# A change to a kernel

A Trainium2 kernel in raw Bass. Each change is traced through the code before it is run; then its result is given, and at the end why.

## The inputs

From the reference program:

~~~python
kernel_name = 'mk_xattn_ffn_d1_seqx_r4_f5fc03'
~~~

The reference program's inputs, by name, type and shape:

~~~text
x: float32 [8, 256, 512]
ctx_2048: float32 [8, 256, 512]
L0_xattn_Wi: float32 [1536, 16]
L0_xattn_bi: float32 [16]
L0_xattn_Wf: float32 [1536, 16]
L0_xattn_bf: float32 [16]
L0_xattn_ln_scale: float32 [512]
L0_ffn_gate_up_packed: int32 [2816, 64]
L0_ffn_gate_up_scales: float16 [4, 2816]
L0_ffn_down_packed: int32 [512, 176]
L0_ffn_down_scales: float16 [11, 512]
~~~

## The kernel

This version passes the check below. Parts that the changes do not touch are left out, as marked.

~~~python
from contextlib import ExitStack
import concourse.bass as bass
from concourse import mybir
F32 = mybir.dt.float32
F16 = mybir.dt.float16
I32 = mybir.dt.int32
ALU = mybir.AluOpType
ACT = mybir.ActivationFunctionType
AX = mybir.AxisListType
P = 128
B, S, E, NH = 8, 256, 512, 16
DH = E // NH
PAIRS = B // 2
TT = 2 * S // P
KT = E // P
HG = P // DH
I = 1408
FT = I // P
GU = 2 * FT
NW = E // 8
DW = I // 8
BLKS = 2
UNITS = 2 * KT
PX = 1024.0
EPS_LN = 1e-5
EPS = 1e-6
FP4_SCALE = 16384.0
SIGN_MASK = 0x80008000 - (1 << 32)
MAGN_MASK = 0x0E000E00
VAR_MAX = 1e38
RSQRT_START = float(0x5F3759DF)
GROWS = DH + NH
SCORES_AT = tuple(2 * u + 1 for u in range(UNITS))
SCORES = {h: u for u, h in enumerate(SCORES_AT)}
EXPS = {h - 2: u for u, h in enumerate(SCORES_AT) if u}
MASKS = {0: 0, **EXPS}
VALUES = {h + 1: u for u, h in enumerate(SCORES_AT)}
READ_O = {h + 2: u for u, h in enumerate(SCORES_AT)}
ADD = {h + 2: u for u, h in enumerate(SCORES_AT)}
SPREAD = {SCORES_AT[1] + 3: 2, SCORES_AT[3] + 3: 3}
SQUARES = {SCORES_AT[-2] + 3: 0, SCORES_AT[-1] + 3: 1}
SPARE = 19
TURNS = (*range(KT, 2 * KT), *range(KT))
PARTS = ((0, 1), (2,), (3,))
BEFORE_TURNS, BEFORE_BACK = 5, 5
GU_PREP = {0: range(5), 1: range(5, 7), 2: range(7, 9), 3: range(9, FT)}
DN_PREP = {6: range(4), 7: range(4, 8), 8: range(8, FT)}
DN_WORDS_AT = 2
class Chain:
    def __init__(self, eng, sem):
        self.eng, self.sem, self.per, self.n, self.base = eng, sem, None, 0, 0
    def start(self, p):
        if self.per is None and self.n:
            self.per = self.n
        self.base = 0 if self.per is None else p * self.per
        self.n = 0
    def inc(self, ins):
        ins.then_inc(self.sem, 1)
        self.n += 1
    def wait(self):
        self.eng.wait_ge(self.sem, self.base + self.n)
    def link(self, ins):
        self.inc(ins)
        self.wait()
def xattn_ffn(nc, x, ctx, Wi, bi, Wf, bf, ln_scale, gu_packed, gu_scales, dn_packed, dn_scales, out):
    x_pairs = x.rearrange("(p b) (c q) d -> p q (b c) d", b=2, q=P)
    ctx_pairs = ctx.rearrange("(p b) (c q) d -> p q (b c) d", b=2, q=P)
    out_pairs = out.rearrange("(p b) (c q) d -> p q (b c) d", b=2, q=P)
    negm_dram = nc.dram_tensor("negm_dram", (2 * NH, S), F32, kind="Internal").ap()
    es = ExitStack()
    with es:
        def sb(name, shape, dt=F32):
            return es.enter_context(nc.sbuf_tensor(name, shape, dt))
        def sem(name):
            return es.enter_context(nc.semaphore(name))
        ident = sb("ident", [P, P])
        ident16 = sb("ident16", [P, P], F16)
        neghalf = sb("neghalf", [P, TT])
        bias_col = sb("bias_col", [GROWS, 1])
        ln_row = sb("ln_row", [P, E])
        w_gate = sb("w_gate", [P, 3 * KT, GROWS])
        gu_val = sb("gu_val", [P, GU, KT, P], F16)
        w_down = sb("w_down", [P, FT, E])
        gu_scale = sb("gu_scale", [P, KT * GU])
        dn_scale = sb("dn_scale", [P, FT * KT])
        sc_raw = sb("sc_raw", [KT * GU, P], F16)
        dsc_raw = sb("dsc_raw", [FT * KT, P], F16)
        x_sb = sb("x_sb", [P, TT, E])
        x_res = sb("x_res", [P, TT, E])
        ctx_sb = sb("ctx_sb", [P, TT, E])
        tok = sb("tok", [P, TT, NH, DH + 1])
        xT = sb("xT", [P, 2 * KT, TT * P])
        v_sb = sb("v_sb", [P, TT, NH, DH + 1])
        q_diag = sb("q_diag", [P, 2, HG, TT * P])
        negm = sb("negm", [P, 4, HG, S])
        dmat = sb("dmat", [P, 2, BLKS, HG, P])
        vw = sb("vw", [P, 2, HG, DH + 1])
        state = sb("state", [P, 2, HG, DH + 1])
        own_rows = sb("own_rows", [P, HG, DH + 1])
        later = sb("later", [P, 2, HG, DH + 1])
        decay = sb("decay", [P, 2, NH])
        yT = sb("yT", [P, 2, KT, TT * P], F16)
        ffn = sb("ffn", [P, 8, TT * P])
        th = sb("th", [P, 2, TT * P])
        hT = sb("hT", [P, FT, TT * P])
        gates = negm[0:NH, 0].rearrange("q h s -> q (h s)").rearrange("q (g s) -> q g s", g=2)
        am = negm[0:NH, 1].rearrange("q h s -> q (h s)").rearrange("q (g s) -> q g s", g=2)
        lf = negm[0:NH, 2:4].rearrange("q u h s -> q (u h s)").rearrange("q (g s) -> q g s", g=4)
        nm = sb("nm", [NH, TT * P])
        aT = sb("aT", [P, 2, 2 * NH])
        floor = sb("floor", [P, 2, 2, NH])
        bst = sb("bst", [P, 2, TT, 6])
        mv = sb("mv", [P, 2, TT, 2])
        vv = sb("vv", [P, 2, TT])
        rs = sb("rs", [P, 2, TT])
        rk = sb("rk", [P, TT])
        vmean = sb("vmean", [P, 2, TT * NH])
        hn = sb("hn", [P, 4, TT * NH])
        hr = sb("hr", [P, TT * NH])
        ssq = sb("ssq", [P, TT])
        ms = sb("ms", [P, TT])
        yr = sb("yr", [P, TT])
        gu_words = x_res[:].rearrange("p a b -> p (a b)").bitcast(I32)[:, 0:GU * NW].rearrange(
            "p (o w) -> p o w", o=GU)
        dn_words = th[:].rearrange("p a b -> p (a b)").bitcast(I32)[:, 0:KT * DW].rearrange(
            "p (o w) -> p o w", o=KT)
        bits = yT[:].rearrange("p a b c -> p (a b c)").bitcast(I32)
        gu_bits = hT[:].rearrange("p a b -> p (a b)").bitcast(I32).rearrange(
            "p (o w i) -> p o w i", o=GU, i=4)
        gu_fp4 = hT[:].rearrange("p a b -> p (a b)").bitcast(F16).rearrange(
            "p (o k) -> p o k", o=GU)
        dn_bits = ffn[:].rearrange("p a b -> p (a b)").bitcast(I32)[:, 0:KT * 4 * DW].rearrange(
            "p (o w i) -> p o w i", o=KT, i=4)
        dn_fp4 = ffn[:].rearrange("p a b -> p (a b)").bitcast(F16)[:, 0:KT * I].rearrange(
            "p (o g w i h) -> p o i g w h", o=KT, g=FT, i=4, h=2)
        dn_f32 = hT[:].rearrange("p a b -> p (a b)").rearrange("p (o k) -> p o k", o=KT)
        xg = ffn[:, 0:TT]
        yn = tok[:].rearrange("p a b c -> p a (b c)")[:, :, 0:E]
        osq = dmat[:].rearrange("p a b c d -> p (a b c d)")[:, 0:TT * E].rearrange(
            "p (g d) -> p g d", d=DH)
        pf = es.enter_context(nc.psum_tensor("pf", [P, 4, 512], F32))
        pq = es.enter_context(nc.psum_tensor("pq", [P, 3, 512], F32))
        po = es.enter_context(nc.psum_tensor("po", [P, 512], F32))
        pm = pq[:, 2]
        def spare(q, h):
            if isinstance(q, int) and q == PAIRS - 1:
                return h % 2 == 1
            return h == 0 or h % 2 == 1 and h >= SPARE
        def bank(q, h, g):
            if spare(q, h):
                return pq[:, g] if g < 3 else po[:]
            return pf[:, g]
        def bank_y(p, n):
            if isinstance(p, int) and p == 0:
                return pq[:, n % 2]
            return pq[:, 2] if n % 2 == 0 else po[:]
        s_const = sem("s_const")
        s_words = sem("s_words")
        s_x = sem("s_x")
        s_xg = sem("s_xg")
        s_ctx = sem("s_ctx")
        s_res = sem("s_res")
        s_nm = sem("s_nm")
        s_negm = [sem(f"s_negm{i}") for i in range(4)]
        s_out = sem("s_out")
        const_ready = sem("const_ready")
        wg_ready = sem("wg_ready")
        sc_done = sem("sc_done")
        sc_ready = sem("sc_ready")
        fp4_ready = sem("fp4_ready")
        gut_done = sem("gut_done")
        gut_read = sem("gut_read")
        dn32_ready = sem("dn32_ready")
        dnt_done = sem("dnt_done")
        dnt_read = sem("dnt_read")
        waits_taken = sem("waits_taken")
        dve_w = sem("dve_w")
        dve_g1 = sem("dve_g1")
        dve_g2 = sem("dve_g2")
        dve_p = sem("dve_p")
        act_g = sem("act_g")
        var1_ready = sem("var1_ready")
        rstd1_ready = sem("rstd1_ready")
        xn_ready = sem("xn_ready")
        vmean_ready = sem("vmean_ready")
        v_ready = sem("v_ready")
        xT_done = sem("xT_done")
        xT_read = sem("xT_read")
        g_done = sem("g_done")
        absf_ready = sem("absf_ready")
        softp_ready = sem("softp_ready")
        nm_ready = sem("nm_ready")
        am_ready = sem("am_ready")
        back_done = sem("back_done")
        aT_ready = sem("aT_ready")
        floor_ready = sem("floor_ready")
        qdiag_ready = sem("qdiag_ready")
        qk_done = sem("qk_done")
        vw_ready = sem("vw_ready")
        st_done = sem("st_done")
        state_ready = sem("state_ready")
        later_ready = sem("later_ready")
        o_whole = sem("o_whole")
        exp_done = sem("exp_done")
        mask_done = sem("mask_done")
        prod_done = sem("prod_done")
        pv_done = sem("pv_done")
# ... lines 208 to 231 left out
        def take_wait(eng):
            eng.sem_inc(waits_taken, 1)
        block = es.enter_context(nc.Block())
        @block.sync
        def _(sp):
            def load_ctx(p):
                if not (isinstance(p, int) and p == 0):
                    sp.wait_ge(st_done, UNITS * p)
                    take_wait(sp)
                    sp.wait_ge(xT_done, 2 * KT * p)
                    take_wait(sp)
                    sp.wait_ge(v_ready, TT * p)
                sp.dma_start(ctx_sb[:], ctx_pairs[p]).then_inc(s_ctx, 16)
            def load_xg(p, q):
                if q is not None:
                    sp.wait_ge(acc_ready, 4 * FT * q + 4 * FT)
                elif p > 0:
                    sp.wait_ge(dn32_ready, 4 * KT)
                sp.dma_start(xg, x_pairs[p]).then_inc(s_xg, 16)
            def load_x(p):
                sp.dma_start(x_sb[:], x_pairs[p]).then_inc(s_x, 16)
            def keep_residual(q):
                sp.wait_ge(yn_ready, q + 1)
                take_wait(sp)
                sp.wait_ge(x1_ready, 4 * q + 4)
                take_wait(sp)
                sp.dma_start(x_res[:], x_sb[:]).then_inc(s_res, 16)
                sp.wait_ge(s_res, 16 * q + 16)
                take_wait(sp)
# ... lines 261 to 273 left out
            def late_negm(p):
                for u in range(4, UNITS):
                    sp.wait_ge(exp_done, UNITS * p + u - 3)
                    load_units((u,))
            def load_units(units):
                for u in units:
                    hg, b = u // 2, u % 2
                    r = b * NH + hg * HG
                    sp.dma_start(negm[:, u % 4].rearrange("q h s -> q (h s)"),
                                 negm_dram[r:r + HG, :].rearrange("h s -> (h s)").partition_broadcast(P)
                                 ).then_inc(s_negm[u % 4], 16)
            def store(q, tiles):
                for tt in tiles:
                    sp.wait_ge(o_ready, TT * (q + 1) + tt + 1)
                    sp.dma_start(out_pairs[q][:, tt], x_res[:, tt]).then_inc(s_out, 16)
                if tt == TT - 1:
                    sp.wait_ge(s_out, 16 * TT * q + 16 * TT)
                    take_wait(sp)
            def iteration(p, q, n):
                if q is not None:
                    keep_residual(q)
                if p is not None:
                    load_x(p)
                    late_negm(p)
                    if q is None:
                        load_xg(n, q)
                    if n is not None:
                        load_ctx(n)
                if n is not None and q is not None:
                    load_xg(n, q)
                if q is not None:
                    store(q, range(2))
                if n is not None:
                    spread_negm(n)
                if q is not None:
                    store(q, range(2, TT))
            load_xg(0, None)
            load_ctx(0)
            for i, w in enumerate((Wi, Wf)):
                sp.dma_start(w_gate[:, :, i * DH:i * DH + NH], w.rearrange("(k q) h -> q k h", q=P)
                             ).then_inc(s_const, 16)
            for i, v in enumerate((bi, bf)):
# ... lines 316 to 330 left out
        def _(pool):
            def setup():
# ... lines 333 to 340 left out
                pool.memset(q_diag[:], 0.0).then_inc(const_ready, 1)
                pool.memset(w_gate[:, :, NH:DH], 0.0).then_inc(const_ready, 1)
                pool.memset(own_rows[:], float(DH) ** -0.5).then_inc(const_ready, 1)
                pool.wait_ge(const_ready, 8)
# ... lines 345 to 352 left out
            def rstd1(p):
                pool.wait_ge(var1_ready, p + 1)
                pool.tensor_tensor(rs[:, 0], vv[:, 0], neghalf[:, 0:TT], ALU.pow).then_inc(rstd1_ready, 1)
            def centre_v(p):
                pool.wait_ge(vmean_ready, p + 1)
                pool.wait_ge(s_ctx, 16 * p + 16)
                if not (isinstance(p, int) and p == 0):
                    pool.wait_ge(pv_done, UNITS * p)
                for tt in range(TT):
                    m = vmean[:, 1, tt * NH:(tt + 1) * NH].unsqueeze(2).to_broadcast([P, NH, DH])
                    pool.tensor_tensor(v_sb[:, tt, :, 0:DH],
                                       ctx_sb[:, tt].rearrange("q (h d) -> q h d", d=DH), m, ALU.add
                                       ).then_inc(v_ready, 1)
# ... lines 366 to 393 left out
            def norm2(p):
                pool.wait_ge(var2_ready, p + 1)
                pool.tensor_tensor(rs[:, 1], vv[:, 1], neghalf[:, 0:TT], ALU.pow).then_inc(rstd2_ready, 1)
            def sum_t(q, h):
                pool.wait_ge(t_ready, 4 * FT * q + 2 * h + 2)
                t = ffn[:, 2 * (h % 2)]
                pool.tensor_tensor(t, t, ffn[:, 2 * (h % 2) + 1], ALU.add).then_inc(tsum_ready, 1)
            def gated(q, j):
                pool.wait_ge(acc_ready, 4 * FT * q + 4 * j + 4)
                pool.wait_ge(gg_ready, FT * q + j + 1)
                pool.tensor_tensor(hT[:, j], ffn[:, 6 + j % 2], th[:, j % 2], ALU.mult
                                   ).then_inc(h_ready, 1)
            def down(q, part):
                pool.wait_ge(ms_ready, 3 * q + part + 1)
                c = slice(PARTS[part][0], PARTS[part][-1] + 1)
                pool.tensor_tensor(yr[:, c], ms[:, c], neghalf[:, c], ALU.pow).then_inc(yr_ready, 1)
            def iteration(p, q, n):
                for h in range(GU):
                    if q is not None:
                        sum_t(q, h)
                        if h % 2 == 1 and h > 1:
                            gated(q, h // 2 - 1)
                    if p is not None and h in MASKS:
                        mask(p, MASKS[h])
                    if q is None and h == 14:
                        rstd1(n)
                if q is None:
                    post(p)
                    norm2(p)
                    centre_v(n)
                    return
                if q is not None:
                    gated(q, FT - 1)
                if p is not None:
                    post(p)
                if n is not None:
                    rstd1(n)
                if p is not None:
                    norm2(p)
                if q is not None:
                    down(q, 0)
                if n is not None:
                    centre_v(n)
                if q is not None:
                    down(q, 1)
                    down(q, 2)
# ... lines 440 to 448 left out
        def _(act):
            chain = Chain(act, act_g)
            def read_xT(p, half):
                for m in range(half * KT, half * KT + KT):
                    n = TURNS[m]
                    act.wait_ge(xT_done, 2 * KT * p + m + 1)
                    if m == 0 and not (isinstance(p, int) and p == 0):
                        act.wait_ge(qdiag_ready, NH * p)
                        act.wait_ge(qk_done, BLKS * UNITS * p)
                        act.wait_ge(pv_done, UNITS * p)
                    act.activation(xT[:, n], pq[:, m % 2], ACT.Copy).then_inc(xT_read, 1)
            def softplus(p):
                chain.start(p)
                act.wait_ge(absf_ready, p + 1)
                chain.link(act.activation(lf[:, 1], lf[:, 0], ACT.Exp, scale=-1.0))
                act.activation(lf[:, 2], lf[:, 1], ACT.Ln, bias=1.0).then_inc(softp_ready, 1)
            def floors(p):
                act.wait_ge(aT_ready, p + 1)
                if not (isinstance(p, int) and p == 0):
                    act.wait_ge(hvar_ready, p)
                act.activation(floor[:].rearrange("q b c h -> q c b h"),
                               pm[:, 4 * NH:8 * NH].rearrange("q (c b h) -> q c b h", c=2, b=2),
                               ACT.Exp).then_inc(floor_ready, 1)
                act.activation(decay[:].rearrange("q b h -> q (b h)"), pm[:, 8 * NH:10 * NH], ACT.Exp
                               ).then_inc(floor_ready, 1)
            def exps(p, u):
                hg, b = u // 2, u % 2
                act.wait_ge(s_negm[u % 4], 32 * p + 16 * (u // 4) + 16)
                act.wait_ge(aT_ready, p + 1)
                if u >= 2:
                    act.wait_ge(pv_done, UNITS * p + u - 1)
                elif not (isinstance(p, int) and p == 0):
                    act.wait_ge(hvar_ready, p)
                for h in range(HG):
                    bh = b * NH + hg * HG + h
                    for c in range(BLKS):
                        last = act.activation(dmat[:, u % 2, c, h], negm[:, u % 4, h, c * P:(c + 1) * P],
                                              ACT.Exp, bias=aT[:, c, bh:bh + 1])
                last.then_inc(exp_done, 1)
            def read_o(p, u):
                hg, b = u // 2, u % 2
                act.wait_ge(pv_done, UNITS * p + u + 1)
                act.activation(tok[:, 2 * b:2 * b + 2, hg * HG:(hg + 1) * HG, :].rearrange(
                                   "q c h d -> q c (h d)"),
                               po[:, 0:2 * HG * (DH + 1)].rearrange("q (c n) -> q c n", c=2),
                               ACT.Copy).then_inc(o_read, 1)
            def squares(p, b):
                act.wait_ge(o_whole, UNITS * p + UNITS - 1 + b)
                act.wait_ge(pv_done, UNITS * p + UNITS - 1 + b)
                g = slice(b * 2 * NH, (b + 1) * 2 * NH)
                act.activation(osq[:, g], tok[:].rearrange("q t h d -> q (t h) d")[:, g, 0:DH], ACT.Square
                               ).then_inc(osq_ready, 1)
            def read_yT(p):
                for n in range(KT):
                    act.wait_ge(yT_done, KT * p + n + 1)
                    if n == 0 and not (isinstance(p, int) and p == 0):
                        act.wait_ge(pu_done, 8 * FT * p)
                    act.activation(yT[:, 0, n], bank_y(p, n), ACT.Copy).then_inc(yh_ready, 1)
            def scale_t(q, h):
                o = h // 2 + h % 2 * FT
                if h >= 2:
                    act.wait_ge(acc_ready, 4 * FT * q + 2 * h - 3)
                for g in range(2):
                    act.wait_ge(pu_done, 8 * FT * q + 4 * h + g + 1)
                    act.activation(ffn[:, 2 * (h % 2) + g], bank(q, h, g), ACT.Copy,
                                   scale=gu_scale[:, g * GU + o:g * GU + o + 1]).then_inc(t_ready, 1)
            def tanh(q, j):
                act.wait_ge(acc_ready, 4 * FT * q + 4 * j + 2)
                if j >= 2:
                    act.wait_ge(h_ready, FT * q + j - 1)
                act.activation(th[:, j % 2], ffn[:, 4 + j % 2], ACT.Tanh, scale=0.5).then_inc(th_ready, 1)
            def down(q, tt):
                act.wait_ge(dn_done, TT * q + tt + 1)
                if tt == 0:
                    act.wait_ge(h_ready, FT * q + FT)
                if tt > 0:
                    act.wait_ge(ss_ready, TT * q + tt)
                act.activation(th[:, 0], pf[:, tt], ACT.Square, accum_out=ssq[:, tt:tt + 1]
                               ).then_inc(ss_ready, 1)
            def read_scales():
                act.wait_ge(sc_done, 1)
                act.activation(gu_scale[:].rearrange("q (g w o) -> q g w o", g=KT, w=2)[:, :, 0],
                               pf[:, 0].bitcast(F16)[:, 0:KT * GU].rearrange(
                                   "q (g w o) -> q g w o", g=KT, w=2)[:, :, 0],
                               ACT.Copy, scale=1.0 / PX).then_inc(sc_ready, 1)
                act.activation(gu_scale[:].rearrange("q (g w o) -> q g w o", g=KT, w=2)[:, :, 1],
                               pf[:, 0].bitcast(F16)[:, 0:KT * GU].rearrange(
                                   "q (g w o) -> q g w o", g=KT, w=2)[:, :, 1],
                               ACT.Copy, scale=0.5 / PX).then_inc(sc_ready, 1)
                act.activation(dn_scale[:], pf[:, 1].bitcast(F16)[:, 0:FT * KT], ACT.Copy,
                               scale=FP4_SCALE).then_inc(sc_ready, 1)
            def prepare(j):
                for n in GU_PREP.get(j, ()):
                    act.wait_ge(gut_done, n + 1)
                    act.activation(gu_val[:, 2 * n:2 * n + 2].rearrange("q o g k -> q (o g k)"),
                                   pf[:, n % 4].bitcast(F16), ACT.Copy, scale=FP4_SCALE).then_inc(gut_read, 1)
                for n in DN_PREP.get(j, ()):
                    act.wait_ge(dnt_done, n + 1)
                    act.activation(w_down[:, n], pf[:, n % 4], ACT.Copy).then_inc(dnt_read, 1)
            def iteration(p, q, n):
                for h in range(GU):
                    if q is not None:
                        scale_t(q, h)
                    elif h % 2 == 0 and h > 0:
                        prepare(h // 2)
                    if p is not None and h in READ_O:
                        read_o(p, READ_O[h])
                    if q is not None:
                        if h % 2 == 0 and h > 0:
                            tanh(q, h // 2 - 1)
                    if p is not None:
                        if h in EXPS:
                            exps(p, EXPS[h])
                        if h in SQUARES:
                            squares(p, SQUARES[h])
                if q is not None:
                    tanh(q, FT - 1)
                if q is not None:
                    down(q, 0)
                    down(q, 1)
                if n is not None:
                    read_xT(n, 0)
                if p is not None and q is not None:
                    read_yT(p)
                if n is not None:
                    read_xT(n, 1)
                    softplus(n)
                if q is not None:
                    down(q, 2)
                if q is None:
                    read_yT(p)
                if n is not None:
                    floors(n)
                    exps(n, 0)
                if q is not None:
                    down(q, 3)
            read_xT(0, 0)
            read_xT(0, 1)
            read_scales()
            softplus(0)
            prepare(0)
            floors(0)
            exps(0, 0)
            iteration(0, None, 1)
            with act.Fori(1, PAIRS - 1) as p:
                iteration(p, p - 1, p + 1)
            iteration(PAIRS - 1, PAIRS - 2, None)
            iteration(None, PAIRS - 1, None)
        @block.tensor
        def _(pe):
            def turn_x(p, half):
                first = isinstance(p, int) and p <= 1
                for m in range(half * KT, half * KT + KT):
                    n = TURNS[m]
                    if m == 0:
                        pe.wait_ge(s_ctx, 16 * p + 16)
                        if not (isinstance(p, int) and p == 0):
                            pe.wait_ge(prod_done, BLKS * UNITS * p)
                            pe.wait_ge(later_ready, UNITS * p)
                        if not first:
                            pe.wait_ge(t_ready, 4 * FT * (p - 1))
                    if m == KT:
                        pe.wait_ge(xn_ready, p + 1)
                    if m >= 2:
                        pe.wait_ge(xT_read, 2 * KT * p + m - 1)
                    for tt in range(TT):
                        c = slice((n % KT) * P, (n % KT + 1) * P)
                        src = xg[:, tt, c] if n < KT else ctx_sb[:, tt, c]
                        last = pe.transpose(pq[:, m % 2, tt * P:(tt + 1) * P], src, ident[:])
                    last.then_inc(xT_done, 1)
            def gate_sums(p):
                pe.wait_ge(xT_read, 2 * KT * (p + 1))
                if isinstance(p, int) and p == 0:
                    pe.wait_ge(wg_ready, 1)
                elif not (isinstance(p, int) and p == 1):
                    pe.wait_ge(yh_ready, KT * p)
                    pe.wait_ge(yl_ready, KT * p)
                for k in range(2 * KT):
                    last = pe.matmul(pm[0:GROWS, :], w_gate[:, k], xT[:, k], start=(k == 0), stop=(k == 2 * KT - 1))
                last.then_inc(g_done, 1)
            def turn_back(p):
                pe.wait_ge(am_ready, 2 * p + 2)
                take_wait(pe)
                for w in range(2):
                    for c in range(2):
                        for b in range(2):
                            k = (2 * (2 * w + c) + b) * NH
                            last = pe.transpose(pm[:, k:k + NH], am[:, w, b * S + c * P:b * S + (c + 1) * P],
                                                ident[0:NH, 0:NH])
                for b in range(2):
                    last = pe.transpose(pm[:, (8 + b) * NH:(9 + b) * NH], lf[:, 0, b * S + P:(b + 1) * S],
                                        ident[0:NH, 0:NH])
                last.then_inc(back_done, 1)
            def scores(p, q, u):
                hg, b = u // 2, u % 2
                pe.wait_ge(qdiag_ready, NH * p + HG * (hg + 1))
                if u == 0:
                    pe.wait_ge(floor_ready, 2 * p + 2)
                for blk in range(BLKS):
                    if u > 0:
                        pe.wait_ge(prod_done, BLKS * UNITS * p + BLKS * (u - 1) + blk + 1)
                    elif q is not None:
                        pe.wait_ge(*((t_ready, 4 * FT * q + 1), (acc_ready, 4 * FT * q + 1))[blk])
                    t0 = b * S + blk * P
                    pe.matmul(pq[:, 2 * blk], xT[:, KT + hg, t0:t0 + P],
                              q_diag[:, hg % 2, :, t0:t0 + P], start=True, stop=True).then_inc(qk_done, 1)
            def state_sums(p, q, u):
                hg, b = u // 2, u % 2
                pe.wait_ge(vw_ready, UNITS * p + u + 1)
                if u > 0:
                    pe.wait_ge(later_ready, UNITS * p + u)
                elif q is not None:
                    pe.wait_ge(t_ready, 4 * FT * q + 2)
                pe.matmul(pq[:, 1, 0:HG * (DH + 1)], ctx_sb[:, 2 * b, hg * P:(hg + 1) * P],
                          vw[:, u % 2].rearrange("q h d -> q (h d)"), start=True, stop=True
                          ).then_inc(st_done, 1)
            def values(p, q, u):
                hg, b = u // 2, u % 2
                if u == 0 and q is not None:
                    pe.wait_ge(acc_ready, 4 * FT * q + 2)
                if u == 0:
                    pe.wait_ge(v_ready, TT * p + TT)
                if u > 0:
                    pe.wait_ge(o_read, UNITS * p + u)
                elif not (isinstance(p, int) and p == 0):
                    pe.wait_ge(o_read, UNITS * p)
                for s in range(2):
                    pe.wait_ge(prod_done, BLKS * UNITS * p + BLKS * u + 1 + s)
                    for h in range(HG):
                        pe.matmul(po[:, (s * HG + h) * (DH + 1):(s * HG + h + 1) * (DH + 1)],
                                  dmat[:, u % 2, s, h], v_sb[:, 2 * b + s, hg * HG + h],
                                  start=True, stop=True)
                pe.wait_ge(state_ready, UNITS * p + u + 1)
                pe.matmul(pq[:, 1, HG * (DH + 1):2 * HG * (DH + 1)], xT[:, hg, b * S + P:(b + 1) * S],
                          state[:, u % 2].rearrange("q h d -> q (h d)"), start=True, stop=True
                          ).then_inc(pv_done, 1)
            def turn_y(p):
                pe.wait_ge(yn_ready, p + 1)
                if isinstance(p, int) and p == 0:
                    pe.wait_ge(xT_read, 2 * KT * 2)
                else:
                    pe.wait_ge(prod_done, BLKS * UNITS * (p + 1))
                    pe.wait_ge(o_read, UNITS * (p + 1))
                    pe.wait_ge(acc_ready, 4 * FT * p)
                for n in range(KT):
                    if n >= 2:
                        pe.wait_ge(yh_ready, KT * p + n - 1)
                        pe.wait_ge(yl_ready, KT * p + n - 1)
                    for tt in range(TT):
                        last = pe.transpose(bank_y(p, n)[:, tt * P:(tt + 1) * P],
                                            yn[:, tt, n * P:(n + 1) * P], ident[:])
                    last.then_inc(yT_done, 1)
            def ffn_up(q, h):
                if h == 0:
                    pe.wait_ge(yh_ready, KT * q + KT)
                    pe.wait_ge(yl_ready, KT * q + KT)
                prev = h - 1 if h and spare(q, h - 1) == spare(q, h) else h - 2
                if spare(q, h) and h == 0:
                    pe.wait_ge(xT_read, 2 * KT * (q + 2))
                    pe.wait_ge(floor_ready, 2 * (q + 2))
                    pe.wait_ge(o_read, UNITS * (q + 1))
                elif spare(q, h) and (prev < 0 or not spare(q, prev)):
                    pairs = PAIRS if isinstance(q, int) and q == PAIRS - 1 else q + 2
                    pe.wait_ge(prod_done, BLKS * UNITS * pairs)
                    pe.wait_ge(later_ready, UNITS * pairs)
                    pe.wait_ge(o_read, UNITS * pairs)
                for g in range(KT):
                    if spare(q, h) and (prev < 0 or not spare(q, prev)):
                        pass
                    elif prev < 0 or spare(q, prev) != spare(q, h):
                        pe.wait_ge(o_ready, TT * q + g + 1)
                    elif g < 2:
                        pe.wait_ge(t_ready, 4 * FT * q + 2 * prev + 1 + g)
                    else:
                        pe.wait_ge(acc_ready, 4 * FT * q + 2 * prev - 1 + g)
                    for part in range(2):
                        last = pe.matmul(bank(q, h, g), gu_val[:, h // 2 + h % 2 * FT, g], yT[:, part, g],
                                         start=(part == 0), stop=(part == 1))
                    last.then_inc(pu_done, 1)
            def down(q, tt, js):
                if tt == 0 and js[0] == 0:
                    pe.wait_ge(t_ready, 4 * FT * (q + 1) - 2)
                if tt == 2 and js[0] == 0:
                    pe.wait_ge(acc_ready, 4 * FT * (q + 1) - 2)
                for j in js:
                    if tt == 0:
                        pe.wait_ge(h_ready, FT * q + j + 1)
                    last = pe.matmul(pf[:, tt], hT[:, j, tt * P:(tt + 1) * P], w_down[:, j],
                                     start=(j == 0), stop=(j == FT - 1))
                if js[-1] == FT - 1:
                    last.then_inc(dn_done, 1)
            def prepare(j):
                if j == 0:
                    pe.wait_ge(const_ready, 6)
                    pe.wait_ge(s_const, 16 * 7)
                    pe.transpose(pf[:, 0].bitcast(F16)[:, 0:KT * GU], sc_raw[:], ident16[0:KT * GU, 0:KT * GU])
                    pe.transpose(pf[:, 1].bitcast(F16)[:, 0:FT * KT], dsc_raw[:],
                                 ident16[0:FT * KT, 0:FT * KT]).then_inc(sc_done, 1)
                for n in GU_PREP.get(j, ()):
                    if n == 0:
                        pe.wait_ge(sc_ready, 3)
                    pe.wait_ge(fp4_ready, 1 if 2 * n + 1 < FT else 2)
                    if n >= 4:
                        pe.wait_ge(gut_read, n - 3)
                    for o in range(2):
                        for g in range(KT):
                            k = (o * KT + g) * P
                            last = pe.transpose(
                                pf[:, n % 4].bitcast(F16)[:, k:k + P],
                                gu_fp4[:, 2 * n + o, g * P:(g + 1) * P],
                                ident16[:])
                    last.then_inc(gut_done, 1)
                for n in DN_PREP.get(j, ()):
                    if n == 0:
                        pe.wait_ge(dn32_ready, 4 * KT)
                        pe.wait_ge(gut_read, FT)
                    if n >= 4:
                        pe.wait_ge(dnt_read, n - 3)
                    for o in range(KT):
                        last = pe.transpose(
                            pf[:, n % 4, o * P:(o + 1) * P],
                            dn_f32[:, o, n * P:(n + 1) * P],
                            ident[:])
                    last.then_inc(dnt_done, 1)
            def iteration(p, q, n):
                for h in range(GU):
                    if q is not None:
                        ffn_up(q, h)
                    elif h % 2 == 0 and h > 0:
                        prepare(h // 2)
                    if p is not None:
                        if q is None and h in VALUES and VALUES[h] + 1 < UNITS:
                            scores(p, q, VALUES[h] + 1)
                        if h in VALUES:
                            values(p, q, VALUES[h])
                            if q is None and VALUES[h] + 1 < UNITS:
                                state_sums(p, q, VALUES[h] + 1)
                        if h in SCORES and (q is not None or SCORES[h] == 0):
                            scores(p, q, SCORES[h])
                            state_sums(p, q, SCORES[h])
                if q is not None:
                    down(q, 0, range(FT))
                    down(q, 1, range(FT))
                    down(q, 2, range(BEFORE_TURNS))
                if n is not None:
                    turn_x(n, 0)
                if p is not None and q is not None:
                    turn_y(p)
                if n is not None:
                    turn_x(n, 1)
                    gate_sums(n)
                if q is not None:
                    down(q, 2, range(BEFORE_TURNS, FT))
                    down(q, 3, range(BEFORE_BACK))
                if q is None:
                    turn_y(p)
                if n is not None:
                    turn_back(n)
                if q is not None:
                    down(q, 3, range(BEFORE_BACK, FT))
# ... lines 809 to 821 left out
        def _(dve):
            g1, g2, po_steps = Chain(dve, dve_g1), Chain(dve, dve_g2), Chain(dve, dve_p)
            def stats(chain, src, k, tt):
                chain.link(dve.bn_stats(bst[:, k, tt], src))
                take_wait(dve)
                chain.inc(dve.bn_aggr(mv[:, k, tt], bst[:, k, tt]))
            def norm1_sums(p, tiles=range(TT)):
                if tiles[0] == 0:
                    g1.start(p)
                    dve.wait_ge(s_xg, 16 * p + 16)
                for tt in tiles:
                    stats(g1, xg[:, tt], 0, tt)
                if tiles[-1] < TT - 1:
                    return
                g1.wait()
                dve.tensor_scalar(vv[:, 0], mv[:, 0, :, 1], EPS_LN, None, ALU.add).then_inc(var1_ready, 1)
            def norm1(p):
                dve.wait_ge(rstd1_ready, p + 1)
                for tt in range(TT):
                    last = dve.tensor_scalar(xg[:, tt], xg[:, tt], mv[:, 0, tt, 0:1], rs[:, 0, tt:tt + 1],
                                             ALU.subtract, ALU.mult)
                last.then_inc(xn_ready, 1)
            def v_means(p):
                dve.wait_ge(s_ctx, 16 * p + 16)
                g1.link(dve.tensor_reduce(vmean[:, 0], ctx_sb[:].rearrange("q t (h d) -> q (t h) d", d=DH),
                                       AX.X, ALU.add))
                dve.tensor_scalar(vmean[:, 1], vmean[:, 0], -1.0 / DH, None, ALU.mult).then_inc(vmean_ready, 1)
            def spread_q(p, hg):
                dve.wait_ge(xT_read, 2 * KT * p + KT + hg + 1)
                if isinstance(p, int) and p == 0 and hg == 0:
                    dve.wait_ge(const_ready, 10)
                if hg >= 2:
                    dve.wait_ge(qk_done, BLKS * (UNITS * p + 2 * (hg - 1)))
                for h in range(HG):
                    r = slice(h * DH, (h + 1) * DH)
                    dve.tensor_copy(q_diag[r, hg % 2, h], xT[r, hg]).then_inc(qdiag_ready, 1)
            def gate_rows(p):
                g2.start(p)
                dve.wait_ge(g_done, p + 1)
                if isinstance(p, int) and p == 0:
                    dve.wait_ge(s_const, 16 * 7)
                f = slice(DH, DH + NH)
                g2.link(dve.tensor_scalar(gates[:, 1], pm[f, :], bias_col[f], None, ALU.add))
                dve.scalar_tensor_tensor(lf[:, 0], gates[:, 1], -1.0, gates[:, 1], ALU.mult, ALU.max
                                         ).then_inc(absf_ready, 1)
                g2.link(dve.tensor_scalar(gates[:, 0], pm[0:NH, :], bias_col[0:NH], None, ALU.add))
            def scans(p):
                dve.wait_ge(softp_ready, p + 1)
                g2.link(dve.scalar_tensor_tensor(lf[:, 3], gates[:, 1], 0.0, lf[:, 2], ALU.min, ALU.subtract))
                batches = slice(0, S), slice(S, 2 * S)
                for b in batches:
                    g2.inc(dve.tensor_tensor_scan(lf[:, 1, b], lf[:, 3, b], lf[:, 3, b], 0.0, ALU.add, ALU.min))
                g2.wait()
                ins = dve.tensor_tensor(am[:, 0], gates[:, 0], lf[:, 1], ALU.subtract)
                ins.then_inc(am_ready, 1)
                dve.wait_ge(am_ready, 2 * p + 1)
                for b in batches:
                    g2.inc(dve.tensor_tensor_scan(lf[:, 2, b], am[:, 0, b], am[:, 0, b], -3.0e38,
                                                  ALU.max, ALU.max))
                g2.wait()
                if not (isinstance(p, int) and p == 0):
                    dve.wait_ge(s_nm, 16 * p)
                dve.tensor_scalar(nm[:], lf[:, 2], -1.0, None, ALU.mult).then_inc(nm_ready, 1)
                dve.wait_ge(nm_ready, p + 1)
                for b in range(2):
                    c = slice(b * S + P, (b + 1) * S)
                    g2.inc(dve.tensor_scalar(lf[:, 0, c], nm[:, c], nm[:, b * S + P - 1:b * S + P], None,
                                             ALU.subtract))
                g2.wait()
                dve.scalar_tensor_tensor(am[:, 1], lf[:, 2], -1.0, lf[:, 1], ALU.mult, ALU.subtract
                                         ).then_inc(am_ready, 1)
            def read_a(p):
                dve.wait_ge(back_done, p + 1)
                dve.tensor_copy(aT[:].rearrange("q c n -> q (c n)"), pm[:, 0:4 * NH]).then_inc(aT_ready, 1)
            def products(p, u, blks):
                for blk in blks:
                    if blk == 0:
                        dve.wait_ge(mask_done, 2 * UNITS * p + 2 * u + 2)
                        dve.wait_ge(vw_ready, UNITS * p + u + 1)
                    dve.wait_ge(qk_done, BLKS * UNITS * p + BLKS * u + blk + 1)
                    d = dmat[:, u % 2, blk].rearrange("q h s -> q (h s)")
                    dve.scalar_tensor_tensor(d, pq[:, 2 * blk], float(DH) ** -0.5, d, ALU.mult, ALU.mult
                                             ).then_inc(prod_done, 1)
            def keep_state(p, u):
                dve.wait_ge(st_done, UNITS * p + u + 1)
                dve.tensor_tensor(state[:, u % 2], pq[:, 1, 0:HG * (DH + 1)].rearrange(
                    "q (h d) -> q h d", h=HG), own_rows[:], ALU.mult).then_inc(state_ready, 1)
            def later_part(p, u):
                hg, b = u // 2, u % 2
                dve.wait_ge(pv_done, UNITS * p + u + 1)
                if u == 0:
                    dve.wait_ge(floor_ready, 2 * p + 2)
                dve.tensor_tensor(later[:, u % 2], pq[:, 1, HG * (DH + 1):2 * HG * (DH + 1)].rearrange(
                                      "q (h d) -> q h d", h=HG),
                                  decay[:, b, hg * HG:(hg + 1) * HG].unsqueeze(2).to_broadcast(
                                      [P, HG, DH + 1]), ALU.mult).then_inc(later_ready, 1)
            def add_later(p, u):
                hg, b = u // 2, u % 2
                dve.wait_ge(o_read, UNITS * p + u + 1)
                dve.wait_ge(later_ready, UNITS * p + u + 1)
                o = tok[:, 2 * b + 1, hg * HG:(hg + 1) * HG, :]
                dve.tensor_tensor(o, o, later[:, u % 2], ALU.add).then_inc(o_whole, 1)
# ... lines 924 to 954 left out
            def norm2_sums(p):
                for tt in range(TT):
                    dve.wait_ge(x1_ready, TT * p + tt + 1)
                    stats(po_steps, x_sb[:, tt], 1, tt)
                po_steps.wait()
                dve.tensor_scalar(vv[:, 1], mv[:, 1, :, 1], EPS_LN, None, ALU.add).then_inc(var2_ready, 1)
            def norm2(p):
                dve.wait_ge(rstd2_ready, p + 1)
                po_steps.link(dve.tensor_scalar(rk[:], rs[:, 1], PX, None, ALU.mult))
                for tt in range(TT):
                    last = dve.tensor_scalar(yn[:, tt].rearrange("q (w i h) -> q w h i", i=4, h=2),
                                             x_sb[:, tt].rearrange("q (w h i) -> q w h i", i=4, h=2),
                                             mv[:, 1, tt, 0:1], rk[:, tt:tt + 1], ALU.subtract, ALU.mult)
                last.then_inc(yn_ready, 1)
            def low_yT(p):
                for n in range(KT):
                    dve.wait_ge(yh_ready, KT * p + n + 1)
                    dve.tensor_tensor(yT[:, 1, n], bank_y(p, n), yT[:, 0, n], ALU.subtract
                                      ).then_inc(yl_ready, 1)
            def ffn_up(q, h, p, u):
                j, w = h // 2, h % 2
                o = j + w * FT
                if u is not None:
                    products(p, u, (0,))
                acc = ffn[:, 4 + 2 * w + j % 2]
                if w == 1 and j >= 2:
                    dve.wait_ge(h_ready, FT * q + j - 1)
                dve.wait_ge(tsum_ready, 2 * FT * q + h + 1)
                dve.wait_ge(pu_done, 8 * FT * q + 4 * h + 3)
                dve.scalar_tensor_tensor(acc, bank(q, h, 2), gu_scale[:, 2 * GU + o:2 * GU + o + 1],
                                         ffn[:, 2 * w], ALU.mult, ALU.add).then_inc(acc_ready, 1)
                dve.wait_ge(pu_done, 8 * FT * q + 4 * h + 4)
                dve.wait_ge(acc_ready, 4 * FT * q + 2 * h + 1)
                dve.scalar_tensor_tensor(acc, bank(q, h, 3), gu_scale[:, 3 * GU + o:3 * GU + o + 1],
                                         acc, ALU.mult, ALU.add).then_inc(acc_ready, 1)
                if u is not None:
                    products(p, u, (1,))
                    keep_state(p, u)
            def gate(q, j):
                dve.wait_ge(th_ready, FT * q + j + 1)
                dve.scalar_tensor_tensor(th[:, j % 2], th[:, j % 2], 1.0, ffn[:, 4 + j % 2],
                                         ALU.add, ALU.mult).then_inc(gg_ready, 1)
            def down(q, part):
                tiles = PARTS[part]
                c = slice(tiles[0], tiles[-1] + 1)
                dve.wait_ge(ss_ready, TT * q + tiles[-1] + 1)
                dve.tensor_scalar(ms[:, c], ssq[:, c], 1.0 / E, EPS, ALU.mult, ALU.add).then_inc(ms_ready, 1)
                dve.wait_ge(yr_ready, 3 * q + part + 1)
                dve.wait_ge(s_res, 16 * q + 16)
                for tt in tiles:
                    dve.scalar_tensor_tensor(x_res[:, tt], pf[:, tt], yr[:, tt:tt + 1], x_res[:, tt],
                                             ALU.mult, ALU.add).then_inc(o_ready, 1)
            own = [0]
            def step(ins):
                ins.then_inc(dve_w, 1)
                own[0] += 1
                dve.wait_ge(dve_w, own[0])
            def decode(words, dst, a, bb, i):
                step(dve.tensor_scalar(a, words, 12 - 4 * i, SIGN_MASK, ALU.logical_shift_left,
                                       ALU.bitwise_and))
                if i < 3:
                    step(dve.tensor_scalar(bb, words, 9 - 4 * i, MAGN_MASK, ALU.logical_shift_left,
                                           ALU.bitwise_and))
                else:
                    step(dve.tensor_scalar(bb, words, 3, MAGN_MASK, ALU.logical_shift_right,
                                           ALU.bitwise_and))
                step(dve.tensor_tensor(dst(i), a, bb, ALU.bitwise_or))
                if i == 3:
                    dve.sem_inc(fp4_ready, 1)
            def gate_weights():
                dve.wait_ge(s_const, 16 * 7)
                dve.wait_ge(const_ready, 10)
                dve.tensor_tensor(w_gate[:, KT:2 * KT], w_gate[:, KT:2 * KT], w_gate[:, 2 * KT:3 * KT],
                                  ALU.add).then_inc(wg_ready, 1)
            def prepare_up(j):
                dve.wait_ge(s_words, 32)
                o = slice(j * FT, (j + 1) * FT)
                a, bb = (bits[:, k * FT * NW:(k + 1) * FT * NW].rearrange("q (o w) -> q o w", o=FT)
                         for k in range(2))
                for i in range(4):
                    decode(gu_words[:, o], lambda i: gu_bits[:, o, :, i], a, bb, i)
            def prepare_down(j):
                if j < 4:
                    dve.wait_ge(xT_done, 2 * KT)
                    a, bb = (bits[:, k * KT * DW:(k + 1) * KT * DW].rearrange("q (o w) -> q o w", o=KT)
                             for k in range(2))
                    decode(dn_words, lambda i: dn_bits[:, :, :, i], a, bb, j)
                    return
                if j == 4:
                    dve.wait_ge(gut_done, FT)
                    dve.wait_ge(sc_ready, 3)
                o = j - 4
                for i in range(4):
                    s = dn_scale[:].rearrange("q (g o) -> q g o", o=KT)[:, :, o]
                    dve.tensor_tensor(
                        dn_f32[:, o].rearrange("q (g w h i) -> q i g w h", g=FT, h=2, i=4)[:, i],
                        dn_fp4[:, o, i], s.unsqueeze(2).unsqueeze(3).to_broadcast([P, FT, 16, 2]),
                        ALU.mult).then_inc(dn32_ready, 1)
            def iteration(p, q, n):
                for h in range(GU):
                    u = SCORES.get(h) if p is not None else None
                    if u is not None and q is None:
                        products(p, u, range(BLKS))
                        keep_state(p, u)
                    if q is not None:
                        if h % 2 == 0 and h > 0:
                            gate(q, h // 2 - 1)
                        ffn_up(q, h, p, u)
                    elif DN_WORDS_AT <= h < DN_WORDS_AT + 8:
                        prepare_down(h - DN_WORDS_AT)
                    if p is not None and h in VALUES:
                        later_part(p, VALUES[h])
                    if p is not None and h in ADD:
                        add_later(p, ADD[h])
                    if p is not None and h in SPREAD:
                        spread_q(p, SPREAD[h])
                    if q is None and 11 <= h < 11 + TT:
                        norm1_sums(n, (h - 11,))
                    if q is None and h == 11 + TT:
                        norm1(n)
                if q is None:
                    post(p)
                    v_means(n)
                    norm2_sums(p)
                    gate_rows(n)
                    norm2(p)
                    scans(n)
                    low_yT(p)
                    read_a(n)
                    spread_q(n, 0)
                    spread_q(n, 1)
                    return
                if q is not None:
                    gate(q, FT - 1)
                if p is not None:
                    post(p)
                if n is not None:
                    norm1_sums(n)
                if p is not None:
                    norm2_sums(p)
                if n is not None:
                    norm1(n)
                if p is not None:
                    norm2(p)
                    low_yT(p)
                if q is not None:
                    down(q, 0)
                if n is not None:
                    v_means(n)
                    spread_q(n, 0)
                    spread_q(n, 1)
                    gate_rows(n)
                    scans(n)
                if q is not None:
                    down(q, 1)
                if n is not None:
                    read_a(n)
                if q is not None:
                    down(q, 2)
            norm1_sums(0)
            norm1(0)
            v_means(0)
            gate_weights()
            prepare_up(0)
            gate_rows(0)
            spread_q(0, 0)
            spread_q(0, 1)
            scans(0)
            read_a(0)
            prepare_up(1)
            iteration(0, None, 1)
            dve.sem_inc(o_ready, TT)
            with dve.Fori(1, PAIRS - 1) as p:
                iteration(p, p - 1, p + 1)
            iteration(PAIRS - 1, PAIRS - 2, None)
            iteration(None, PAIRS - 1, None)
_INS = ["x", "ctx_2048", "L0_xattn_Wi", "L0_xattn_bi", "L0_xattn_Wf", "L0_xattn_bf", "L0_xattn_ln_scale",
        "L0_ffn_gate_up_packed", "L0_ffn_gate_up_scales", "L0_ffn_down_packed", "L0_ffn_down_scales"]
def kernel(**inputs):
    import numpy as _np
    import concourse.bacc as _bacc
    from concourse import mybir as _mybir
    from concourse.bass_utils import run_bass_kernel_spmd as _run
    nc = _bacc.Bacc("TRN2", target_bir_lowering=False, num_devices=1)
    arrays, args = {}, []
    for name in _INS:
        a = _np.ascontiguousarray(inputs[name])
        arrays[f"in_{name}"] = a
        args.append(nc.dram_tensor(f"in_{name}", a.shape, _mybir.dt.from_np(a.dtype), kind="ExternalInput").ap())
    args.append(nc.dram_tensor("out_0", (B, S, E), F32, kind="ExternalOutput").ap())
    xattn_ffn(nc, *args)
    r = _run(nc, [arrays], core_ids=[0])
    return r.results[0]["out_0"]
~~~

## The check

Each version is built for the chip and then run in the instruction-level simulator with its race detector on. The run must end, and the outputs must be finite and agree with the reference within bounds. A version can fail by a data race, a semaphore race, a deadlock, NaN or inf, wrong values, a read of memory that it has not written, or a refusal by the build. The simulator fills memory that was never written with NaN and refuses most reads of bytes that still belong to an earlier tile. The race detector takes semaphore waits and drains, with what follows from them, as order. Queue order serves between TensorE's matmuls and transposes, except in the row-tile case below; on another engine it does not order a compute instruction's write after an earlier compute instruction's read, whatever the distance. It also counts as data races, when nothing orders them, two engines on one PSUM bank and 32-partition quadrant, reads included; two matmuls from different row tiles of one tiling mode into one bank and quadrant; and two Pool instructions in which different Q7 cores both read or both write the same 16 partitions, the cores being counted from each operand's start partition. A wait on an engine's compute instruction covers its earlier compute instructions. Most reads of SBUF or PSUM bytes last written under another tensor's name are refused, padding included.

## Change 1, to the kernel above

~~~diff
--- before.py
+++ after.py
@@ -39,7 +39,7 @@
 ADD = {h + 2: u for u, h in enumerate(SCORES_AT)}
 SPREAD = {SCORES_AT[1] + 3: 2, SCORES_AT[3] + 3: 3}
 SQUARES = {SCORES_AT[-2] + 3: 0, SCORES_AT[-1] + 3: 1}
-SPARE = 19
+SPARE = 17
 TURNS = (*range(KT, 2 * KT), *range(KT))
 PARTS = ((0, 1), (2,), (3,))
 BEFORE_TURNS, BEFORE_BACK = 5, 5
@@ -1118,8 +1118,8 @@
             prepare_up(0)
             gate_rows(0)
             spread_q(0, 0)
+            scans(0)
             spread_q(0, 1)
-            scans(0)
             read_a(0)
             prepare_up(1)
             iteration(0, None, 1)
~~~

### Trace

1. Hunk 1 sets `SPARE` from 19 to 17. It feeds `spare(q, h)`, hence `bank(q, h, g)` (pf against pq 0..2 and po) and the waits of PE `ffn_up`. Hunk 2 moves `scans(0)` before `spread_q(0, 1)` in the DVE startup; it touches am, lf, nm, q_diag, `am_ready`, `nm_ready`, `qdiag_ready` and the chain g2.

2. Which steps become spare? UNITS = 8, GU = 22, and SCORES_AT is 1, 3, ..., 15. For q other than the integer 3, `h == 0 or h % 2 == 1 and h >= SPARE` gave {0, 19, 21} and now gives {0, 17, 19, 21}. For q = 3 the first return applies (all odd h), so nothing changes there. Only h = 17 moves, from pf to pq[0], pq[1], pq[2], po.

3. Who else uses those banks near h = 17? Scores and state sums of unit 7 are at h = 15, and `values` of unit 7 is at h = 16, writing po and the upper part of pq[1]. READ_O and ADD map unit 7 to h = 17. So po holds unit 7's output until `read_o(p, 7)` has run.

4. Does PE guard this? In `ffn_up(q, 17)`, spare(16) is False and spare(17) True, so prev = 15, and spare(15) is False. The branch taken is `elif spare(q, h) and (prev < 0 or not spare(q, prev))`, with pairs = q + 2. First Fori trip: p = 1, q = 0, pairs = 2. The waits are prod_done >= 32, later_ready >= 16, o_read >= 16. The bank reuse is thus ordered by semaphores, so no bank race is seen here.

5. Can each be met before PE passes h = 17?
   - prod_done: `products(1, 7, (1,))` is in DVE `ffn_up` at h = 15, giving 32. It can be met.
   - later_ready: `later_part(1, 7)` is at DVE h = 16, after `values(1, 7)` on PE at h = 16. It reaches 16.
   - o_read: only `read_o` increments it, once per unit. Iteration 0 gives 8; p = 1 gives units 0..6 at h = 3..15, total 15. The sixteenth is `read_o(1, 7)` in ACT's h = 17 step.

6. Where does ACT stand at h = 17? The loop body issues `scale_t(q, h)` first and only then `if p is not None and h in READ_O: read_o(p, READ_O[h])`. `scale_t(0, 17)` waits `pu_done, 8 * FT * q + 4 * h + g + 1` = 69 for g = 0. Through h = 16 PE has made 4 * 17 = 68 increments. The 69th is the g = 0 matmul pair of `ffn_up(0, 17)`, which stands behind o_read >= 16.

7. That is a cycle: PE waits for o_read 16, which is behind ACT's wait for pu_done 69, which is behind PE's wait. ACT and PE each run their own stream in order, so neither later instruction is reached. At the former threshold of 19, the spare entry came at h = 19, with `read_o(1, 7)` already issued in ACT's h = 17 step; that cycle did not exist.

8. Could p = 0 fail earlier? Iteration (0, None, 1) runs no `ffn_up`, so `spare` is not consulted. The first consult is in the Fori, whose symbolic q falls to the second return. Steps h = 0..16 of that trip use the old banks and waits. h = 18 has prev = 16, also in pf; h = 19 has prev = 17, spare, taking t_ready and acc_ready; neither is reached.

9. Hunk 2: does `scans(0)` need `spread_q(0, 1)`? It waits softp_ready 1, from ACT `softplus(0)`, which needs absf_ready from the preceding `gate_rows(0)`. ACT's `read_scales` before it needs PE's sc_done, which waits on const_ready and s_const, not on qdiag_ready. `prepare(0)` on PE needs fp4_ready 1, given by `prepare_up(0)` before either call. PE's startup order is left out.

10. Does `spread_q(0, 1)` lose an order? It waits xT_read >= 6 itself, and `const_ready` 10 was waited in `spread_q(0, 0)`, which stays earlier. It writes q_diag slot 1 and touches no am, lf or nm. Its increments bring qdiag_ready to 8 either way, and the chain g2 keeps its own count. Mask, post, setup and spread_negm are partly unseen; none of the waits in the cycle lies in them.

11. Weighing: the moved `scans(0)` closes harmlessly. The lowered threshold makes PE demand the last o_read before the ACT step that yields it, on every schedule, in the first Fori trip. The forecast is a hang at h = 17, with PE on o_read >= 16 and ACT on pu_done >= 69.

Verdict before the run: it deadlocks (chance of passing: 2 in 100).

### Result

The version deadlocked.

~~~text
DeadlockException: Deadlock detected!
simulate(): machine quiescent with 23 timeline(s) still parked — deadlock:
  core 0 I-1519: parked on SemWait { wait: SyncWait { sync_type: semaphore, id: 166, ant_name: Some("pu_done"), wait_mode: sem_ge_reg, wait_value: None, wait_reg: Some("Activation_tmp_1516") }, receive_overhead_ns: 8 }
  core 0 I-170: parked on SemWait { wait: SyncWait { sync_type: semaphore, id: 169, ant_name: Some("acc_ready"), wait_mode: sem_ge_reg, wait_value: None, wait_reg: Some("SP_tmp_167") }, receive_overhead_ns: 0 }
  core 0 I-3128: parked on SemWait { wait: SyncWait { sync_type: semaphore, id: 154, ant_name: Some("o_read"), wait_mode: sem_ge_reg, wait_value: None, wait_reg: Some("PE_tmp_2613") }, receive_overhead_ns: 29 }
[cut]
~~~

## Trying a fix

Step 7 holds: `PE_tmp_2613` on `o_read` and `Activation_tmp_1516` on `pu_done` are its two waits; values sit in registers, and the message is cut. `SPARE = 17` sets it off. ACT must run `read_o` before `scale_t`, which keeps the threshold and PE's bank guard.

~~~diff
--- before.py
+++ after.py
@@ -548,10 +548,10 @@
             def iteration(p, q, n):
                 for h in range(GU):
+                    if p is not None and h in READ_O:
+                        read_o(p, READ_O[h])
                     if q is not None:
                         scale_t(q, h)
                     elif h % 2 == 0 and h > 0:
                         prepare(h // 2)
-                    if p is not None and h in READ_O:
-                        read_o(p, READ_O[h])
                     if q is not None:
                         if h % 2 == 0 and h > 0:
~~~

`read_o(p, u)` at h = 2u + 3 needs only `pv_done` from PE's step 2u + 2, whose inputs come from earlier ACT steps. `o_read` therefore reaches 16 before PE's step 17 finishes waiting. All increment counts stay equal. The new risk is lost order for the `tok` write, but `scale_t(q, 2)` already waited behind the earlier `turn_y`. Steps 19 and 21 wait on step 17 or 19 of the same banks, so a second fault looks unlikely. Chance of passing: 91 in 100.

The patched version passed the check.

The run confirms that the order of `read_o` and `scale_t` alone broke this cycle, and that step 17 runs clean in the spare banks, though the patched version was not run on a chip. The patch cures the fault and keeps both hunks. It moves the wait for `pv_done` ahead of `scale_t` for all eight units, where only unit 7 needed it, so by the code a narrower move should do (not run). Hunk 1 was not tested alone.

## Why change 1 failed

The deciding rule is the program order of each engine's stream, read from the code: an increment cannot come before a wait that stands ahead of it. At 19, `read_o(p, 7)` in ACT's step 17 preceded `scale_t(q, 19)`, and that distance protected the same entry wait. A chip would hang too (not run): the Trainium skill's page "Debugging Trainium Hangs" names an unsatisfiable set of semaphore waits as a usual cause.

The trace in hindsight. The forecast was right, and steps 5 to 7 decided it. The patched version keeps the moved `scans(0)`, which settles the doubt of steps 9 and 10 for this check, including the PE startup order that step 9 could not see. It also keeps `SPARE = 17`, so it bears out step 4 on the bank reuse at h = 17, and it runs through h = 18 and h = 19, whose waits step 8 read and which the failing version did not reach. The lines of the cycle are printed, except the calls of `iteration` on PE. That PE runs the same trips is taken from the calls on ACT and DVE, and the message shows PE parked on `o_read`.

To carry over. When a threshold moves a bank switch to an earlier step, check that every increment its entry wait demands can be issued before the engine that issues it waits for anything that stands behind that entry wait.
